# A change to a kernel

A Trainium2 kernel in raw Bass. Each change is traced through the code before it is run; then its result is given, and at the end why.

## The inputs

The reference program's inputs, by name, type and shape:

~~~text
x: float32 [128, 64, 128]
ctx_1024: float32 [128, 64, 128]
mask_BxSxS2_bf0: bool [128, 64, 64]
L0_attn_Wq: float32 [128, 128]
L0_attn_bq: float32 [128]
L0_attn_Wk: float32 [128, 128]
L0_attn_bk: float32 [128]
L0_attn_Wv: float32 [128, 128]
L0_attn_bv: float32 [128]
L0_attn_Wo: float32 [128, 128]
L0_attn_bo: float32 [128]
L0_xattn_Wq: float32 [128, 128]
L0_xattn_Wk: float32 [128, 128]
L0_xattn_Wv: float32 [128, 128]
L0_xattn_Wo: float32 [128, 128]
L0_ffn_W1: float32 [8, 512, 128]
L0_ffn_W2: float32 [8, 128, 512]
L0_ffn_Wr: float32 [8, 128]
~~~

## The kernel

This version passes the check below. Parts that the changes do not touch are left out, as marked.

~~~python
import numpy as np
import concourse.bass as bass
from concourse import mybir
from contextlib import ExitStack
F32, F16, BF16, U8, U32, I32 = (mybir.dt.float32, mybir.dt.float16, mybir.dt.bfloat16, mybir.dt.uint8, mybir.dt.uint32, mybir.dt.int32)
ACT = mybir.ActivationFunctionType
ALU = mybir.AluOpType
AX = mybir.AxisListType
B, S, D = 128, 64, 128
TOK = B * S
P = 128
NT = TOK // P
GT = 4
GTOK = GT * P
G = NT // GT
GB = GTOK // S
# ... lines 17 to 31 stand in the diff
        self.dk = D // heads
        self.quads = heads // 4
        self.nh = self.quads * 2
        self.wq, self.wk, self.wv, self.wo = w
# ... lines 36 to 43 left out
def wait(eng, sem, value):
    if isinstance(value, int) and value <= 0:
        return
    eng.wait_ge(sem, value)
def wait_apart(eng, sem, value, reached, count):
    value = value if isinstance(value, int) else eng.to_reg(value)
    eng.wait_ge(reached, count)
    wait(eng, sem, value)
def first_group(g):
# ... lines 53 to 59 stand in the diff
            return ctx.enter_context(nc.sbuf_tensor(name, shape, dt))
        def sem(name):
            return ctx.enter_context(nc.semaphore(name))
        X = sb("X", [P, NT, D], F32)
        ident = sb("ident", [P, P], F32)
        cst = sb("cst", [P, NX], F32)
# ... lines 66 to 72 left out
        bh = sb("bh", [2, 4 * D], F16)
        bl = sb("bl", [2, 4 * D], F32)
        b2 = sb("b2", [P, 4 * D], F16)
# ... lines 76 to 85 stand in the diff
        cin = [sb(f"cin{i}", [P, GT, D], F32) for i in range(2)]
        cth = [sb(f"cth{i}", [P, GTOK], F16) for i in range(2)]
        ctl = [sb(f"ctl{i}", [P, GTOK], F16) for i in range(2)]
# ... lines 89 to 97 left out
        for la in (SELF, CROSS):
# ... lines 99 to 102 left out
        rc = [sb(f"rc{i}", [P, HB, 4], F32) for i in range(2)]
        at = [sb(f"at{i}", [P, GT, D], F32) for i in range(2)]
        ath = sb("ath", [P, GTOK], F16)
# ... lines 106 to 146 stand in the diff
        mask_done = sem("mask_done")
# ... lines 148 to 165 stand in the diff
            with eng.Fori(1, G // 2 - 1) as j:
                body(2 * j, 0, 2)
                body(2 * j + 1, 1, 2)
# ... lines 169 to 175 left out
        def _(sp):
            sp.dma_start(ident[:], const[:, 0:P]).then_inc(ld_w, 16)
            sp.dma_start(cst[:], const[:, P:P + NX]).then_inc(ld_w, 16)
            sp.dma_start(Wf[:], wstack.rearrange("w p d -> p w d")).then_inc(ld_w, 16)
            sp.dma_start(Wrf[:], wr).then_inc(ld_w, 16)
            sp.dma_start(bf[0:1, :], biases).then_inc(ld_w, 16)
            sp.dma_start(bf[1:2, :], biases).then_inc(ld_w, 16)
            for g in range(2):
                sp.dma_start(X[:, g * GT:(g + 1) * GT, :], x_v[g]).then_inc(ld_x[g], 16)
            with sp.Fori(1, G // 2) as j:
# ... lines 186 to 200 stand in the diff
                    wait_apart(sp, sc["ct"], 2 * j + i - 1, ld_x[i], 16)
                    sp.dma_start(cin[i][:], c_v[bass.ds(2 * j + i, 1)].rearrange("o p t d -> p (o t) d")).then_inc(ld_c[i], 16)
# ... lines 203 to 235 stand in the diff
                        for par in range(2):
                            nc.gpsimd.memset(v[S * jp:S * jp + S, par, :, jp, :, la.dk:la.dk + 1], WS).then_inc(pool_ready, 1)
            def stage(g, i, done, transposed):
                if not isinstance(g, int) or g >= 2:
                    wait_apart(pool, transposed, g - 1, pool_ready, POOL_READY)
                nc.gpsimd.tensor_copy(xs[i][:], X[:, bass.ds(g * GT, GT), :]).then_inc(done, 1)
            def inv_std(g, stats_done, before, done):
                wait_apart(pool, stats_done, g + 1, pool_ready, POOL_READY)
                nc.gpsimd.tensor_scalar(ve[:], mv[:, :, 1], EPS, None, ALU.add).then_inc(var_eps, 1)
                pool.wait_ge(var_eps, before + g + 1)
                nc.gpsimd.tensor_tensor(rstd[:], ve[:], mhalf[:], ALU.pow).then_inc(done, 1)
            def convert(g, i):
                wait_apart(pool, ld_m[i], 16 * (g - i) + 32, pool_ready, POOL_READY)
# ... lines 249 to 254 stand in the diff
                    if not la.cross:
                        wait_apart(pool, ld_x[i], 8 * (g - i) + 16, pool_ready, POOL_READY)
                    stage(g, i, s["xs"], s["xt"])
                    if la.cross:
                        convert(g, i)
                def body(g, i, follow):
                    if follow >= 2:
# ... lines 262 to 267 stand in the diff
                inv_std(G - 1, s["mv"], before, s["rs"])
            pool.wait_ge(pool_ready, POOL_READY)
            attention(SELF, 0)
            pool.wait_ge(sems["self"]["fin"], G)
# ... lines 272 to 277 stand in the diff
                ts = slice(g * GT, (g + 1) * GT)
# ... lines 279 to 304 stand in the diff
                (lh, ll), (rh, rl) = l, r
                nc.tensor.matmul(out_, lh, rh, start=start, stop=False, **kw)
                nc.tensor.matmul(out_, lh, rl, start=False, stop=False, **kw)
                return nc.tensor.matmul(out_, ll, rh, start=False, stop=stop, **kw)
            def attention(la):
                s = sems[la.name]
                us = units(la)
                W = 4 * (la.dk + 1)
                def XT(g, i):
# ... lines 314 to 317 left out
                    m.then_inc(s["xt"], 1)
# ... lines 319 to 325 left out
                def proj(out_, w, r, bias, done):
# ... lines 327 to 329 left out
                    m.then_inc(done, 1)
# ... lines 331 to 340 left out
                def Vp(g, i):
                    pe.wait_ge(s["ql"], g + 1)
                    src = (cth[i], ctl[i]) if la.cross else (xth[i], xtl[i])
# ... lines 344 to 349 left out
                def scores(g, u, i):
                    n = g * la.nh + u
                    quad, half = us[u]
# ... lines 353 to 382 left out
                def values(g, u, i):
                    n = g * la.nh + u
                    quad, half = us[u]
# ... lines 386 to 409 left out
                def body(g, i, follow):
                    first = first_group(g)
# ... lines 412 to 458 left out
            pe.wait_ge(sems["self"]["fin"], G)
            attention(CROSS)
            pe.wait_ge(sems["cross"]["fin"], G)
            pe.wait_ge(prep, PREP)
# ... lines 463 to 480 left out
            pe.wait_ge(r_m, 1)
            for n in range(4):
                nc.tensor.matmul(bank[n][:, 0:PB], tri[:], M16[:, n * PB:(n + 1) * PB], start=True, stop=True)
# ... lines 484 to 528 stand in the diff
            nc.scalar.activation(Wh[:], Wf[:], ACT.Copy, scale=WS).then_inc(wh_done, 1)
            def attention(la):
                s = sems[la.name]
                us = units(la)
                def xh(g, i):
                    act.wait_ge(s["xt"], g + 1)
# ... lines 535 to 538 left out
                def qkh(g, i):
                    act.wait_ge(s["q"], g + 1)
                    nc.scalar.activation(qh[:], M0[:], ACT.Copy, scale=la.qscale).then_inc(s["qh"], 1)
                    act.wait_ge(s["k"], g + 1)
                    nc.scalar.activation(kh[:], M1[:], ACT.Copy, scale=IWS).then_inc(s["kh"], 1)
                def classes(g, i, part):
                    act.wait_ge(s["qh"], g + 1)
                    act.wait_ge(s["kh"], g + 1)
                    for c in part:
                        src, dst, c = (qh, qzh[i], c) if c < 4 else (kh, kzh[i], c - 4)
                        k = la.masks + c + (0 if src is qh else 4)
                        m = nc.scalar.activation(dst[:, :, c, :], src[:].rearrange("p (b s) -> p b s", b=GB), ACT.Copy,
                                                 scale=cst[:, k:k + 1])
# ... lines 552 to 602 left out
            act.wait_ge(pool_ready, POOL_READY)
            attention(SELF)
            attention(CROSS)
            act.wait_ge(sems["cross"]["fin"], G)
            for g in range(G):
                ts = slice(g * GT, (g + 1) * GT)
                act.wait_ge(r_xt, g + 1)
                if g >= 2:
                    act.wait_ge(r_lg, g - 1)
                nc.scalar.activation(xth[g % 2][:], bank[g % 2][:], ACT.Copy).then_inc(r_xh, 1)
# ... lines 613 to 625 stand in the diff
            def link(ins):
                links[0] += 1
                ins.then_inc(prep, 1)
                dve.wait_ge(prep, links[0])
            dve.wait_ge(ld_w, 96)
            dve.wait_ge(pool_ready, POOL_READY)
            dve.wait_ge(wh_done, 1)
# ... lines 633 to 636 left out
            link(nc.vector.tensor_scalar(negI[:], ident[:], -1.0, None, ALU.mult))
            link(nc.vector.tensor_scalar(bh[:], bf[:], WS, None, ALU.mult))
            link(nc.vector.scalar_tensor_tensor(out=bl[:], in0=bf[:], scalar=WS, in1=bh[:], op0=ALU.mult, op1=ALU.subtract))
# ... lines 640 to 651 stand in the diff
                W = 4 * (la.dk + 1)
                def low(dst, psum, high, scale, done):
                    nc.vector.scalar_tensor_tensor(out=dst, in0=psum, scalar=scale, in1=high, op0=ALU.mult, op1=ALU.subtract).then_inc(done, 1)
                def xl(g, i):
                    dve.wait_ge(s["xh"], g + 1)
                    nc.vector.tensor_tensor(xtl[i][:], M0[:], xth[i][:], ALU.subtract).then_inc(s["xl"], 1)
                def cl(g, i):
                    dve.wait_ge(s["ch"], g + 1)
                    nc.vector.tensor_tensor(ctl[i][:], M1[:], cth[i][:], ALU.subtract).then_inc(s["cl"], 1)
# ... lines 661 to 665 left out
                def classes(g, i, part):
                    dve.wait_ge(s["ql"], g + 1)
                    dve.wait_ge(s["klo"], g + 1)
                    for c in part:
                        src, dst, c = (ql, qzl[i], c) if c < 4 else (kl, kzl[i], c - 4)
# ... lines 671 to 679 left out
                def norm(g, u, i):
                    n = g * la.nh + u
                    quad, half = us[u]
# ... lines 683 to 686 left out
                    for c in range(2):
                        for b2_ in range(2):
                            rows = slice(S * c, S * c + S)
                            src = PVB[u % 2][rows, 0:HB * W].rearrange("p (t b j c e) -> p t b j c e", t=HB // 2, b=2, j=2, c=2)[:, :, b2_, :, c, 0:la.dk]
# ... lines 691 to 708 left out
                def body(g, i, follow):
                    first = first_group(g)
# ... lines 711 to 751 left out
            def layer_stats(st_sem, mv_sem, g):
# ... lines 753 to 755 left out
                wait_apart(dve, st_sem, g + 1, prep, PREP)
# ... lines 757 to 759 left out
            def layer_norm(rs_sem, g, dst, done):
                dve.wait_ge(rs_sem, g + 1)
                for t in range(GT):
# ... lines 763 to 770 stand in the diff
                if g >= 2:
                    dve.wait_ge(r_lg, g - 1)
                nc.vector.tensor_tensor(xtl[g % 2][:], bank[g % 2][:], xth[g % 2][:], ALU.subtract).then_inc(r_xl, 1)
            dve.wait_ge(r_lg, G)
# ... lines 775 to 778 left out
            nc.vector.tensor_tensor(lg, lg, each(rt[:, 0]), ALU.subtract).then_inc(r_sub, 1)
            dve.wait_ge(r_ex, 1)
# ... lines 781 to 784 left out
            for k in range(2):
                top, first = rt[:, 3 + k], rt[:, 5 + k]
                link(nc.vector.tensor_reduce(top, prob, AX.X, ALU.max))
                link(nc.vector.tensor_tensor(hot[k], prob, each(top), ALU.is_equal))
                link(nc.vector.tensor_tensor(hot[k], hot[k], rank, ALU.mult))
                link(nc.vector.tensor_reduce(first, hot[k], AX.X, ALU.min))
# ... lines 791 to 829 stand in the diff
            link(nc.vector.memset(ones_c, 1.0))
            link(nc.vector.tensor_copy(nt, bank[4][:, 0:NP]))
            link(nc.vector.tensor_tensor_scan(cum, ones_c, nt, 0.0, ALU.mult, ALU.add))
            link(nc.vector.tensor_tensor(start, cum, nt, ALU.subtract))
            link(nc.vector.scalar_tensor_tensor(out=runs_c, in0=start.unsqueeze(2).to_broadcast([P, NP, NT]), scalar=float(P), in1=runs_c,
                                                op0=ALU.mult, op1=ALU.add))
# ... lines 836 to 898 stand in the diff
    return SLOTS[la.name][what]
def kernel(x, ctx_1024, mask_BxSxS2_bf0, L0_attn_Wq, L0_attn_bq, L0_attn_Wk, L0_attn_bk, L0_attn_Wv, L0_attn_bv, L0_attn_Wo,
           L0_attn_bo, L0_xattn_Wq, L0_xattn_Wk, L0_xattn_Wv, L0_xattn_Wo, L0_ffn_W1, L0_ffn_W2, L0_ffn_Wr):
# ... lines 902 to 906 left out
    wstack = np.stack([np.asarray(w) for w in (
        L0_attn_Wq, L0_attn_Wk, L0_attn_Wv, by_head_pair(L0_attn_Wo, SELF),
        np.asarray(L0_xattn_Wq).T, np.asarray(L0_xattn_Wk).T, np.asarray(L0_xattn_Wv).T, by_head_pair(np.asarray(L0_xattn_Wo).T, CROSS))])
    biases = np.concatenate([np.asarray(b) for b in (L0_attn_bq, L0_attn_bk, L0_attn_bv, L0_attn_bo)]).reshape(1, 4 * D)
    const = np.zeros((P, P + NX), np.float32)
    const[:, 0:P] = np.eye(P)
    for la in (SELF, CROSS):
        head = np.arange(P) // la.dk
        quad, pair, second = head // 4, head % 4 // 2, head % 2
        for c in range(4):
# ... lines 917 to 936 stand in the diff
    feeds, args = {}, []
    for name, a in arrays.items():
        feeds[f"{name}_dram"] = np.ascontiguousarray(a)
        args.append(nc.dram_tensor(f"{name}_dram", a.shape, mybir.dt.from_np(a.dtype), kind="ExternalInput").ap())
    args.append(nc.dram_tensor("out_dram", (B, S, D), F32, kind="ExternalOutput").ap())
    program(nc, *args)
    return run_bass_kernel_spmd(nc, [feeds], core_ids=[0]).results[0]["out_dram"]
~~~

## The check

Each version is built for the chip and then run in the instruction-level simulator with its race detector on. The run must end, and the outputs must be finite and agree with the reference within bounds. A version can fail by a data race, a semaphore race, a deadlock, NaN or inf, wrong values, a read of memory that it has not written, or a refusal by the build. The simulator fills memory that was never written with NaN and refuses most reads of bytes that still belong to an earlier tile. The race detector takes semaphore waits and drains, with what follows from them, as order. Queue order serves between TensorE's matmuls and transposes, except in the row-tile case below; on another engine it does not order a compute instruction's write after an earlier compute instruction's read, whatever the distance. It also counts as data races, when nothing orders them, two engines on one PSUM bank and 32-partition quadrant, reads included; two matmuls from different row tiles of one tiling mode into one bank and quadrant; and two Pool instructions in which different Q7 cores both read or both write the same 16 partitions, the cores being counted from each operand's start partition. A wait on an engine's compute instruction covers its earlier compute instructions. Most reads of SBUF or PSUM bytes last written under another tensor's name are refused, padding included.

## Change 1, to the kernel above

~~~diff
--- before.py
+++ after.py
@@ -17,15 +17,19 @@
 HB = GB // 2
 E, DFF, FC = 8, 512, 4
 EPS = 1e-5
+PIECE = 2 * E * DFF // G
 WS = 64.0
 IWS = 1.0 / WS
 BIG = float(2.0 ** 100)
 PAIRS = [(a, b) for a in range(E) for b in range(a + 1, E)]
 NP = len(PAIRS)
-NTILE = 2 * ((TOK // P + NP - 1 + 1) // 2)
-ROWS = NTILE * P
+NTILE = 4 * ((TOK // P + NP - 1 + 3) // 4)
+NJ = NTILE // 4
 PB = NP // 4 * NT
-NX = 24 + P + E + 3 * NP + 2
+ROW = 2 * D + 8
+RW = ROW // 2
+SEG = 16
+NX = 24 + P + E + 2 * NP + 2 + NJ
 class Layer:
     def __init__(self, name, heads, cross, w):
         self.name, self.cross = name, cross
@@ -53,7 +57,7 @@
     return isinstance(g, int) and g == 0
 def units(layer):
     return [(u // 2, u % 2) for u in range(layer.nh)]
-def program(nc, x, ctx_in, mask, wstack, biases, w1, w2, wr, const, out):
+def program(nc, x, ctx_in, mask, wstack, biases, w12, wr, const, out):
     ctx = ExitStack()
     with ctx:
         def sb(name, shape, dt):
@@ -76,10 +80,8 @@
         ones2 = sb("ones2", [P, GTOK], F16)
         bigI = sb("bigI", [P, P], BF16)
         negI = sb("negI", [P, P], BF16)
-        W1h = sb("W1h", [P, E * DFF], F16)
-        W1l = sb("W1l", [P, E * DFF], F16)
-        W2h = sb("W2h", [P, E * DFF], F16)
-        W2l = sb("W2l", [P, E * DFF], F16)
+        W12 = sb("W12", [P, 4 * E * DFF], F16)
+        W1, W2 = W12[:, 0:2 * E * DFF], W12[:, 2 * E * DFF:]
         wst = sb("wst", [P, E * DFF], F32)
         xth = [sb(f"xth{i}", [P, GTOK], F16) for i in range(2)]
         xtl = [sb(f"xtl{i}", [P, GTOK], F16) for i in range(2)]
@@ -106,41 +108,53 @@
         atl = sb("atl", [P, GTOK], F16)
         xs = [sb(f"xs{i}", [P, GT, D], F32) for i in range(2)]
         z = sb("z", [P, GT, D], F32)
-        z2 = sb("z2", [P, GT, D], F32)
         st = sb("st", [P, GT, 6], F32)
         mv = sb("mv", [P, GT, 2], F32)
         ve = sb("ve", [P, GT], F32)
         mhalf = sb("mhalf", [P, GT], F32)
         rstd = sb("rstd", [P, GT], F32)
-        XTa = sb("XTa", [P, 2 * TOK], F16)
-        xhl = XTa[:].rearrange("p (t c) -> p t c", c=2 * D)
+        XTa = sb("XTa", [P, NT * ROW], F16)
+        xhl = XTa[:].rearrange("p (t c) -> p t c", c=ROW)
+        gates = XTa[:].bitcast(F32).rearrange("p (t c) -> p t c", c=RW)[:, :, D:D + 2]
+        rows_out = XTa[:].bitcast(I32).rearrange("p (t c) -> p t c", c=RW)
+        token = rows_out[:, :, D + 2:RW]
         tri = sb("tri", [P, P], F16)
         M16 = vz["self"][0][:].rearrange("p a n b c e -> p (a n b c e)").bitcast(F16)[:, 0:NP * NT]
         over = sb("over", [P, NP], F16)
         pos = sb("pos", [P, NT], U32)
-        tabw = sb("tabw", [P, 2], I32)
-        blank = sb("blank", [P, 2 * D], F16)
-        xd = nc.dram_tensor("xd", (ROWS, 2 * D), F16).ap()
-        yd = nc.dram_tensor("yd", (ROWS, 2 * D), F32).ap()
+        place = sb("place", [P, NJ + 1], BF16)
+        lot = sb("lot", [P, 2], BF16)
+        tabw = sb("tabw", [P, NJ], I32)
+        blank = sb("blank", [P, RW], I32)
+        xd = nc.dram_tensor("xd", (NTILE * P, RW), I32).ap()
         lg, prob, hot0, hot1 = (wst[:, n * NT * E:(n + 1) * NT * E].rearrange("p (t e) -> p t e", e=E) for n in range(4))
         hot = (hot0, hot1)
         rt = wst[:, 4 * NT * E:4 * NT * E + 7 * NT].rearrange("p (r t) -> p r t", t=NT)
-        yg = [wst[:, o:o + 2 * GTOK].rearrange("p (t k d) -> p t k d", t=GT, k=2) for o in (0, 2560)]
         scr = qz[:].rearrange("p n b c s -> p (n b c s)").bitcast(F32)
         runs, wipe = scr[:, 0:NP * NT], scr[:, NP * NT:2 * NP * NT]
         small = scr[:, 2 * NP * NT:]
+        whl = wst[:, 2 * PIECE:3 * PIECE].bitcast(F16)
+        piece = [wst[:, i * PIECE:(i + 1) * PIECE] for i in range(2)]
+        Xw = X[:].rearrange("p t d -> p (t d)")
+        zr = [Xw[:, n * GTOK:(n + 1) * GTOK].rearrange("p (t d) -> p t d", t=4) for n in range(2)]
+        zo = [Xw[:, 2 * GTOK + n * D:2 * GTOK + (n + 1) * D] for n in range(4)]
+        row = [Xw[:, 3 * GTOK + n * 4 * RW:3 * GTOK + (n + 1) * 4 * RW] for n in range(2)]
+        row16 = [v.bitcast(F16).rearrange("p (t c) -> p t c", c=ROW) for v in row]
+        row_gate = [v.rearrange("p (t c) -> p t c", c=RW)[:, :, D:D + 2] for v in row]
+        row_token = [v.bitcast(U32).rearrange("p (t c) -> p t c", c=RW)[:, :, D + 2] for v in row]
+        dest = sb("dest", [P, 2, 4], U32)
         kzh, kzl = ([XTa[:, n * 4 * GTOK:(n + 1) * 4 * GTOK].rearrange("p (b c s) -> p b c s", b=GB, c=4) for n in (m, m + 1)]
                     for m in (0, 2))
         s32 = pr + [xs[i][:].rearrange("p t d -> p (t d)") for i in range(2)]
         sh = [qh, kh] + xth
         sl = [ql, kl] + xtl
         xt = [q[:].rearrange("p (c r) -> p c r", c=2) for q in cth + ctl]
-        yb = [at[n // 2][:, 2 * (n % 2):2 * (n % 2) + 2, :].rearrange("p k d -> p (k d)") for n in range(4)]
         bank = [ctx.enter_context(nc.psum_tensor(f"bank{i}", [P, 512], F32)) for i in range(8)]
         SC, TB, PVB, M0, M1 = bank[0:2], bank[2:4], bank[4:6], bank[6], bank[7]
         ld_x = [sem("ld_x0"), sem("ld_x1")]
-        ld_w, ld_w1, ld_w2 = sem("ld_w"), sem("ld_w1"), sem("ld_w2")
-        pool_ready, prep, wh_done, w1_split, w2_split = (sem(n) for n in "pool_ready prep wh_done w1_split w2_split".split())
+        ld_w, ld_piece = sem("ld_w"), [sem("ld_piece0"), sem("ld_piece1")]
+        pool_ready, prep, wh_done, w_scaled, w_high, w_low, w_split = (
+            sem(n) for n in "pool_ready prep wh_done w_scaled w_high w_low w_split".split())
         var_eps = sem("var_eps")
         ld_c = [sem("ld_c0"), sem("ld_c1")]
         ld_m = [sem("ld_m0"), sem("ld_m1")]
@@ -148,18 +162,22 @@
         NAMES = ("xs xt xh xl ct ch cl q qh ql k kh klo kl kz v vh s mx inj ex t ph pv rc nm at ah al o zz st mv rs fin").split()
         sems = {la.name: {n: sem(f"{la.name}_{n}") for n in NAMES} for la in (SELF, CROSS)}
         r_xt, r_xh, r_xl, r_lg, r_hr, r_lr = (sem(n) for n in "r_xt r_xh r_xl r_lg r_hr r_lr".split())
-        r_sub, r_ex, r_mk, r_m, r_rank, r_ov, r_nt, r_pos, r_tab, cleared = (sem(n) for n in "r_sub r_ex r_mk r_m r_rank r_ov r_nt r_pos r_tab cleared".split())
-        sent = [sem(f"sent{n}") for n in range(4)]
-        f_h, f_si, f_sl, f_y, f_ev, f_z, f_ac, f_st, f_mv, f_rs, f_fin, stored = (sem(n) for n in (
-            "f_h f_si f_sl f_y f_ev f_z f_ac f_st f_mv f_rs f_fin stored").split())
+        r_sub, r_ex, r_mk, r_m, r_rank, r_ov, r_nt, r_pos, r_lot, r_word, r_tab, r_id, cleared = (sem(n) for n in (
+            "r_sub r_ex r_mk r_m r_rank r_ov r_nt r_pos r_lot r_word r_tab r_id cleared".split()))
+        sent = [sem(f"sent{n}") for n in range(NT // SEG)]
+        f_h, f_si, f_sl, f_y, f_xs, f_id, f_a, f_z, f_st, f_ag, f_rs, f_fin, f_go = (sem(n) for n in (
+            "f_h f_si f_sl f_y f_xs f_id f_a f_z f_st f_ag f_rs f_fin f_go".split()))
         ld_t = [sem(f"ld_t{n}") for n in range(4)]
-        st_y = [sem(f"st_y{n}") for n in range(4)]
-        ld_y = [sem(f"ld_y{n}") for n in range(2)]
+        ld_r = [sem(f"ld_r{n}") for n in range(2)]
+        put = [sem(f"put{n}") for n in range(4)]
+        xd_v = xd.bitcast(F16).rearrange("(n r) c -> n r c", r=2 * P)
+        xd_r = xd.rearrange("(j t p) c -> j p t c", t=4, p=P)
+        out_rows = out.rearrange("b s d -> (b s) d")
         block = ctx.enter_context(nc.Block())
         x_v = x.rearrange("b s d -> (b s) d").rearrange("(g t p) d -> g p t d", t=GT, p=P)
         c_v = ctx_in.rearrange("b s d -> (b s) d").rearrange("(g t p) d -> g p t d", t=GT, p=P)
-        o_v = out.rearrange("b s d -> (b s) d").rearrange("(g t p) d -> g p t d", t=GT, p=P)
         m_v = mask.rearrange("(g b) q k -> g q b k", b=GB)
+        w12_v = w12.rearrange("p (n c) -> n p c", c=PIECE)
         def over_groups(eng, body):
             body(0, 0, G - 1)
             body(1, 1, G - 2)
@@ -186,15 +204,18 @@
                 for i in range(2):
                     wait_apart(sp, ld_x[i], 16 * j, ld_x[i], 16)
                     sp.dma_start(X[:, bass.ds((2 * j + i) * GT, GT), :], x_v[bass.ds(2 * j + i, 1)].rearrange("o p t d -> p (o t) d")).then_inc(ld_x[i], 16)
-            sp.dma_start(wst[:], w1).then_inc(ld_w1, 16)
+            for i in range(2):
+                sp.dma_start(piece[i], w12[:, i * PIECE:(i + 1) * PIECE]).then_inc(ld_piece[i], 16)
             sp.wait_ge(pool_ready, POOL_READY)
-            sp.dma_start(xd.rearrange("(p r) c -> p r c", p=P), blank[:].unsqueeze(1).to_broadcast([P, ROWS // P, 2 * D])).then_inc(cleared, 16)
+            sp.dma_start(xd.rearrange("(p r) c -> p r c", p=P), blank[:].unsqueeze(1).to_broadcast([P, NTILE, RW])).then_inc(cleared, 16)
             for g in range(2):
                 sp.dma_start(cin[g][:], c_v[g]).then_inc(ld_c[g], 16)
                 for c in range(2):
                     sp.dma_start(mraw[g][S * c:S * c + S], m_v[g]).then_inc(ld_m[g], 16)
-            sp.wait_ge(w1_split, 2)
-            sp.dma_start(wst[:], w2).then_inc(ld_w2, 16)
+            with sp.Fori(1, G // 2) as j:
+                for i in range(2):
+                    wait_apart(sp, w_split, 2 * j + i - 1, ld_x[i], 16)
+                    sp.dma_start(piece[i], w12_v[bass.ds(2 * j + i, 1)].rearrange("o p c -> p (o c)")).then_inc(ld_piece[i], 16)
             sc = sems["cross"]
             with sp.Fori(1, G // 2) as j:
                 for i in range(2):
@@ -203,33 +224,39 @@
                     wait_apart(sp, mask_done, 2 * j + i - 1, ld_x[i], 16)
                     for c in range(2):
                         sp.dma_start(mraw[i][S * c:S * c + S], m_v[bass.ds(2 * j + i, 1)].rearrange("o q b k -> q (o b) k")).then_inc(ld_m[i], 16)
-            def load(i):
-                sp.dma_start_transpose(xt[i % 4], xd[i * 2 * P:(i + 1) * 2 * P, :]).then_inc(ld_t[i % 4], 16)
-            def store(i):
-                sp.wait_ge(f_ev, i + 1)
-                sp.dma_start(yd[i * P:(i + 1) * P, :], yb[i % 4]).then_inc(st_y[i % 4], 16)
-            for q in sent:
-                sp.wait_ge(q, 16 * 16)
-            for i in range(4):
-                load(i)
-            for i in range(NTILE):
-                if i % 2 == 1 and i // 2 + 4 < NTILE // 2:
-                    sp.wait_ge(f_h, 2 * i + 2)
-                    load(i // 2 + 4)
-                store(i)
-            for g in range(G):
-                sp.wait_ge(f_fin, g + 1)
-                sp.dma_start(o_v[g], z[:]).then_inc(stored, 16)
-            sp.wait_ge(stored, 16 * G)
+            def load(n, k):
+                sp.dma_start_transpose(xt[k], xd_v[bass.ds(n, 1), :, 0:2 * D].rearrange("o r c -> (o r) c")).then_inc(ld_t[k], 16)
+            def load_rows(j, i):
+                sp.dma_start(row[i].bitcast(I32).rearrange("p (t c) -> p t c", c=RW), xd_r[bass.ds(j, 1)].rearrange("o p t c -> p (o t) c")).then_inc(ld_r[i], 16)
+            def turn(j, i):
+                for m in range(2):
+                    wait_apart(sp, f_h, 8 * j + 4 * m + 4, ld_w, 96)
+                    load(2 * j + m + 4, 2 * i + m)
+                wait_apart(sp, f_z, 4 * j + 4, ld_w, 96)
+                wait_apart(sp, f_id, j + 1, ld_w, 96)
+                load_rows(j + 2, i)
+            for n in range(NT // SEG):
+                sp.wait_ge(sent[n], 16 * SEG)
+            for k in range(2):
+                load(k, k)
+            load_rows(0, 0)
+            for k in range(2, 4):
+                load(k, k)
+            load_rows(1, 1)
+            turn(0, 0)
+            with sp.Fori(0, (NJ - 3) // 2) as j:
+                turn(2 * j + 1, 1)
+                turn(2 * j + 2, 0)
         @block.gpsimd
         def _(pool):
             nc.gpsimd.memset(ones2[:], 1.0).then_inc(pool_ready, 1)
             nc.gpsimd.memset(mhalf[:], -0.5).then_inc(pool_ready, 1)
             nc.gpsimd.memset(b2[:], 0.0).then_inc(pool_ready, 1)
-            nc.gpsimd.memset(blank[:], 0.0).then_inc(pool_ready, 1)
+            nc.gpsimd.memset(blank[:, 0:D + 2], 0).then_inc(pool_ready, 1)
+            nc.gpsimd.memset(blank[:, D + 2:RW], TOK).then_inc(pool_ready, 1)
             zeroed = [nc.gpsimd.memset(v[:].rearrange("p a b c d e -> p (a b c d e)"), 0.0).then_inc(pool_ready, 1)
                       for pair in vz.values() for v in pair]
-            pool.wait_ge(pool_ready, 4 + len(zeroed))
+            pool.wait_ge(pool_ready, 5 + len(zeroed))
             for la in (SELF, CROSS):
                 for v in vz[la.name]:
                     for jp in range(2):
@@ -249,6 +276,17 @@
                 if not isinstance(g, int) or g >= 2:
                     wait_apart(pool, sems["cross"]["s"], (g - 1) * CROSS.nh, pool_ready, POOL_READY)
                 nc.gpsimd.tensor_copy(mbf[i][:], mraw[i][:]).then_inc(mask_done, 1)
+            def split(g, i):
+                high, low = (whl.rearrange("p (c h d) -> p c h d", h=2, d=P)[:, :, n, :] for n in range(2))
+                src = piece[i].rearrange("p (c d) -> p c d", d=P)
+                wait_apart(pool, ld_piece[i], 8 * (g - i) + 16, pool_ready, POOL_READY)
+                nc.gpsimd.tensor_scalar(src, src, WS, None, ALU.mult).then_inc(w_scaled, 1)
+                wait_apart(pool, w_scaled, g + 1, pool_ready, POOL_READY)
+                nc.gpsimd.tensor_copy(high, src).then_inc(w_high, 1)
+                wait_apart(pool, w_high, g + 1, pool_ready, POOL_READY)
+                nc.gpsimd.tensor_tensor(low, src, high, ALU.subtract).then_inc(w_low, 1)
+                wait_apart(pool, w_low, g + 1, pool_ready, POOL_READY)
+                nc.gpsimd.tensor_copy(W12[:, bass.ds(g * 2 * PIECE, 2 * PIECE)], whl).then_inc(w_split, 1)
             def attention(la, before):
                 s = sems[la.name]
                 def ahead(g, i):
@@ -262,6 +300,8 @@
                         ahead(g + 2, i)
                     if not first_group(g):
                         inv_std(g - 1, s["mv"], before, s["rs"])
+                    if not la.cross:
+                        split(g, i)
                 ahead(0, 0)
                 ahead(1, 1)
                 over_groups(pool, body)
@@ -272,6 +312,7 @@
             attention(CROSS, G)
             pool.wait_ge(sems["cross"]["fin"], G)
             nc.gpsimd.memset(wipe, 1.0).then_inc(r_mk, 1)
+            nc.gpsimd.iota(token, pattern=[[P, NT], [0, 2]], base=0, channel_multiplier=1).then_inc(r_id, 1)
             pool.wait_ge(r_mk, 1)
             nc.gpsimd.memset(wipe.rearrange("p (c t) -> p c t", t=NT)[:, :, 0:1], 0.0).then_inc(r_mk, 1)
             for g in range(G):
@@ -279,26 +320,42 @@
                 pool.wait_ge(r_hr, g + 1)
                 nc.gpsimd.tensor_tensor(xhl[:, ts, D:2 * D], X[:, ts, :], xhl[:, ts, 0:D], ALU.subtract).then_inc(r_lr, 1)
             pool.wait_ge(r_lr, G)
+            pool.wait_ge(r_id, 1)
             pool.wait_ge(r_pos, 1)
             pool.wait_ge(cleared, 16)
             for t in range(NT):
+                if t % SEG == 0 and t >= 2 * SEG:
+                    pool.wait_ge(sent[t // SEG - 2], 16 * SEG)
                 nc.gpsimd.indirect_dma_start(out=xd, out_offset=bass.IndirectOffsetOnAxis(ap=pos[:, t:t + 1], axis=0),
-                                             in_=xhl[:, t, :], in_offset=None).then_inc(sent[t // 16], 16)
-            def gather(g):
-                if g >= 2:
-                    pool.wait_ge(f_z, 2 * (g - 2) + 2)
-                for t in range(GT):
-                    n = g * GT + t
-                    nc.gpsimd.indirect_dma_start(out=yg[g % 2][:, t].rearrange("p k d -> p (k d)"), out_offset=None, in_=yd,
-                                                 in_offset=bass.IndirectOffsetOnAxis(ap=pos[:, n:n + 1], axis=0)).then_inc(ld_y[g % 2], 16)
-            for n in range(4):
-                pool.wait_ge(st_y[n], 16 * (NTILE // 4))
-            gather(0)
-            gather(1)
-            for g in range(G):
-                inv_std(g, f_mv, 2 * G, f_rs)
-                if g + 2 < G:
-                    gather(g + 2)
+                                             in_=rows_out[:, t, :], in_offset=None).then_inc(sent[t // SEG], 16)
+            def take(j, i):
+                wait_apart(pool, ld_r[i], 8 * (j - i) + 16, pool_ready, POOL_READY)
+                nc.gpsimd.tensor_tensor(zr[i], row16[i][:, :, 0:D], row16[i][:, :, D:2 * D], ALU.add).then_inc(f_xs, 1)
+                nc.gpsimd.tensor_copy(dest[:, i, :], row_token[i]).then_inc(f_id, 1)
+            def give(j, i, more):
+                inv_std(j, f_ag, 2 * G, f_rs)
+                wait_apart(pool, f_rs, j + 1, pool_ready, POOL_READY)
+                for k in range(4):
+                    if not first_group(j):
+                        wait_apart(pool, put[k], 16 * j, pool_ready, POOL_READY)
+                    nc.gpsimd.tensor_scalar(zo[k], zr[i][:, k, :], mv[:, k, 0:1], rstd[:, k:k + 1], ALU.subtract, ALU.mult).then_inc(f_fin, 1)
+                wait_apart(pool, f_fin, 4 * j + 4, pool_ready, POOL_READY)
+                for k in range(4):
+                    nc.gpsimd.indirect_dma_start(out=out_rows, out_offset=bass.IndirectOffsetOnAxis(ap=dest[:, i, k:k + 1], axis=0), in_=zo[k],
+                                                 in_offset=None, bounds_check=TOK - 1, oob_is_err=False, engine_sem=f_go).then_inc(put[k], 16)
+                if more:
+                    wait_apart(pool, f_go, 4 * j + 4, pool_ready, POOL_READY)
+                    take(j + 2, i)
+            take(0, 0)
+            take(1, 1)
+            give(0, 0, True)
+            with pool.Fori(0, (NJ - 3) // 2) as j:
+                give(2 * j + 1, 1, True)
+                give(2 * j + 2, 0, True)
+            give(NJ - 2, 1, False)
+            give(NJ - 1, 0, False)
+            for k in range(4):
+                pool.wait_ge(put[k], 16 * NJ)
         @block.tensor
         def _(pe):
             def three(out_, l, r, start=True, stop=True, last_inc=None, **kw):
@@ -484,45 +541,65 @@
                 nc.tensor.matmul(bank[4 + n][:, 0:PB], ones2[:, 0:P], M16[:, n * PB:(n + 1) * PB], start=True, stop=True).then_inc(r_rank, 1)
             pe.wait_ge(r_ov, 1)
             nc.tensor.matmul(bank[4][:, 0:NP], ones2[:, 0:P], over[:], start=True, stop=True).then_inc(r_nt, 1)
-            H, Y = bank[0:6], bank[6:8]
-            base = {}
-            def cols(n, f):
-                return bass.ds(base[n] + f * P, P)
-            def up(i, k):
-                n = 2 * i + k
-                base[n] = pe.value_load(tabw[i:i + 1, k:k + 1], min_val=0, max_val=(E - 1) * DFF)
-                if n % 4 == 0:
-                    pe.wait_ge(ld_t[i // 2 % 4], 16 * (i // 8 + 1))
-                if n >= 6:
-                    pe.wait_ge(f_si, n - 5)
-                r = slice(i % 2 * P, i % 2 * P + P)
+            pe.wait_ge(r_lot, 1)
+            nc.tensor.matmul(bank[5][0:1, 0:NJ], lot[:, 0:1], place[:, 0:NJ], start=True, stop=True).then_inc(r_word, 1)
+            H, Y = bank[0:4], bank[4:8]
+            pairs = pe.alloc_register("pairs")
+            def load_word(j):
+                return pe.value_load(tabw[0:1, bass.ds(j, 1)], min_val=0, max_val=E ** 8 - 1)
+            def carried():
+                return pe.snap(pairs, min_val=0, max_val=E ** 8 - 1)
+            def offsets(word, k):
+                return [pe.snap(word // E ** (2 * k + 1 - e) % E * (2 * DFF)) for e in range(2)]
+            def up(q, e, base):
+                r = slice(q % 2 * P, q % 2 * P + P)
                 for f in range(FC):
-                    w = cols(n, f)
-                    m = three(H[n % 6][:, f * P:(f + 1) * P], (W1h[:, w], W1l[:, w]), (xt[i // 2 % 4][:, 0, r], xt[i // 2 % 4][:, 1, r]),
-                              start=f == 0, skip_group_check=True)
+                    w = base[e] + f * 2 * P
+                    m = three(H[(2 * q + e) % 4][:, f * P:(f + 1) * P], (W1[:, bass.ds(w, P)], W1[:, bass.ds(w + P, P)]),
+                              (xt[q // 2][:, 0, r], xt[q // 2][:, 1, r]), start=f == 0, skip_group_check=True)
                 m.then_inc(f_h, 1)
-            def down(i, k):
-                n = 2 * i + k
-                pe.wait_ge(f_sl, n + 1)
-                if k == 0 and i >= 2:
-                    pe.wait_ge(f_ev, i - 1)
+            def down(i, q, e, base):
+                n = (2 * q + e) % 4
+                pe.wait_ge(f_sl, 2 * i + e + 1)
+                if e == 0 and not (isinstance(i, int) and i < 4):
+                    pe.wait_ge(f_z, i - 3)
                 for f in range(FC):
-                    w = cols(n, f)
-                    q = slice(f * P, (f + 1) * P)
-                    m = three(Y[i % 2][:, k * P:(k + 1) * P], (sh[n % 4][:, q], sl[n % 4][:, q]), (W2h[:, w], W2l[:, w]),
-                              start=k == 0 and f == 0, stop=k == 1 and f == FC - 1, skip_group_check=True)
-                if k == 1:
+                    w = base[e] + f * 2 * P
+                    c = slice(f * P, (f + 1) * P)
+                    m = three(Y[q % 4][:, e * P:(e + 1) * P], (sh[n][:, c], sl[n][:, c]), (W2[:, bass.ds(w, P)], W2[:, bass.ds(w + P, P)]),
+                              start=e == 0 and f == 0, stop=e == 1 and f == FC - 1, skip_group_check=True)
+                if e == 1:
                     m.then_inc(f_y, 1)
-            pe.wait_ge(r_tab, 2)
-            pe.wait_ge(w1_split, 2)
-            pe.wait_ge(w2_split, 2)
-            up(0, 0)
-            up(0, 1)
-            for i in range(NTILE):
-                for k in range(2):
-                    if i + 1 < NTILE:
-                        up(i + 1, k)
-                    down(i, k)
+            def turn(j, half, word, last):
+                base = offsets(word, 0)
+                for k in range(4):
+                    i, q, follow = 4 * j + k, 4 * half + k, not (last and k == 3)
+                    if k == 3 and follow:
+                        word = carried()
+                    if follow:
+                        ahead = offsets(word, (k + 1) % 4)
+                        if k % 2 == 1:
+                            pe.wait_ge(ld_t[(q + 1) // 2 % 4], 8 * (j - half) + 16 * ((q + 1) // 8) + 16)
+                    for e in range(2):
+                        if follow:
+                            up((q + 1) % 8, e, ahead)
+                        if k == 1 and e == 0 and not last:
+                            pe.reg_mov(pairs, load_word(j + 1))
+                        down(i, q, e, base)
+                    base = ahead
+            pe.wait_ge(r_tab, 1)
+            pe.wait_ge(w_split, G)
+            word = load_word(0)
+            pe.wait_ge(ld_t[0], 16)
+            first = offsets(word, 0)
+            for e in range(2):
+                up(0, e, first)
+            turn(0, 0, word, False)
+            with pe.Fori(0, (NJ - 3) // 2) as j:
+                turn(2 * j + 1, 1, carried(), False)
+                turn(2 * j + 2, 0, carried(), False)
+            turn(NJ - 2, 1, carried(), False)
+            turn(NJ - 1, 0, carried(), True)
         @block.scalar
         def _(act):
             act.wait_ge(ld_w, 96)
@@ -613,13 +690,14 @@
                 nc.scalar.activation(xhl[:, ts, 0:D], X[:, ts, :], ACT.Copy).then_inc(r_hr, 1)
             act.wait_ge(r_sub, 1)
             nc.scalar.activation(prob, lg, ACT.Exp).then_inc(r_ex, 1)
-            for n in range(2 * NTILE):
-                act.wait_ge(f_h, n + 1)
-                if n >= 4:
-                    act.wait_ge(f_sl, n - 3)
-                    act.wait_ge(f_y, n // 2 - 1)
-                nc.scalar.activation(s32[n % 4][:], bank[n % 6][:], ACT.Silu, scale=IWS)
-                nc.scalar.activation(sh[n % 4][:], bank[n % 6][:], ACT.Silu, scale=IWS).then_inc(f_si, 1)
+            def four(j):
+                for n in range(8):
+                    act.wait_ge(f_h, 8 * j + n + 1)
+                    nc.scalar.activation(s32[n % 4][:], bank[n % 4][:], ACT.Silu, scale=IWS)
+                    nc.scalar.activation(sh[n % 4][:], bank[n % 4][:], ACT.Silu, scale=IWS).then_inc(f_si, 1)
+            four(0)
+            with act.Fori(1, NJ) as j:
+                four(j)
         @block.vector
         def _(dve):
             links = [0]
@@ -640,12 +718,8 @@
             link(nc.vector.tensor_scalar(bf[:], bl[:], ident[0:2, 1:2], None, ALU.mult))
             link(nc.vector.scalar_tensor_tensor(out=b2[0:2, :], in0=bh[:], scalar=ident[0:2, 0:1], in1=bf[:], op0=ALU.mult, op1=ALU.add))
             link(nc.vector.tensor_copy(tri[:], cst[:, 24:24 + P]))
+            link(nc.vector.tensor_copy(place[:, 0:NJ], cst[:, NX - NJ:NX]))
             assert links[0] == PREP
-            def split_w(dst_h, dst_l, ready, done):
-                dve.wait_ge(ready, 16)
-                nc.vector.tensor_scalar(dst_h[:], wst[:], WS, None, ALU.mult).then_inc(done, 1)
-                dve.wait_ge(done, 1)
-                nc.vector.scalar_tensor_tensor(out=dst_l[:], in0=wst[:], scalar=WS, in1=dst_h[:], op0=ALU.mult, op1=ALU.subtract).then_inc(done, 1)
             def attention(la):
                 s = sems[la.name]
                 us = units(la)
@@ -763,8 +837,6 @@
                     m = nc.vector.tensor_scalar(dst[:, t, :], z[:, t, :], mv[:, t, 0:1], rstd[:, t:t + 1], ALU.subtract, ALU.mult)
                 m.then_inc(done, 1)
             attention(SELF)
-            split_w(W1h, W1l, ld_w1, w1_split)
-            split_w(W2h, W2l, ld_w2, w2_split)
             attention(CROSS)
             for g in range(G):
                 dve.wait_ge(r_xh, g + 1)
@@ -791,39 +863,37 @@
                 link(nc.vector.tensor_tensor(hot[k], rank, each(first), ALU.is_equal))
                 if k == 0:
                     link(nc.vector.scalar_tensor_tensor(out=prob, in0=hot[k], scalar=-2.0, in1=prob, op0=ALU.mult, op1=ALU.add))
-            pow2 = cst[:, 24 + P:24 + P + E]
-            code, step_a, step_b = (cst[:, 24 + P + E + n * NP:24 + P + E + (n + 1) * NP] for n in range(3))
-            lane, lane_rows = (cst[:, 24 + P + E + 3 * NP + n:24 + P + E + 3 * NP + n + 1] for n in range(2))
+            o = 24 + P
+            pow2, code, step = cst[:, o:o + E], cst[:, o + E:o + E + NP], cst[:, o + E + NP:o + E + 2 * NP]
+            lane, lane_rows = (cst[:, o + E + 2 * NP + n:o + E + 2 * NP + n + 1] for n in range(2))
             link(nc.vector.tensor_tensor(lg, hot[0], hot[1], ALU.add))
             link(nc.vector.tensor_tensor(lg, lg, pow2.unsqueeze(1).to_broadcast([P, NT, E]), ALU.mult))
             link(nc.vector.tensor_reduce(rt[:, 0], lg, AX.X, ALU.add))
-            chosen = M16.rearrange("p (c t) -> p c t", t=NT)
-            nc.vector.tensor_tensor(chosen, rt[:, 0].unsqueeze(1).to_broadcast([P, NP, NT]),
+            nc.vector.tensor_tensor(M16.rearrange("p (c t) -> p c t", t=NT), rt[:, 0].unsqueeze(1).to_broadcast([P, NP, NT]),
                                     code.unsqueeze(2).to_broadcast([P, NP, NT]), ALU.is_equal).then_inc(r_m, 1)
             dve.wait_ge(r_m, 1)
             link(nc.vector.tensor_tensor(rt[:, 0], rt[:, 3], rt[:, 4], ALU.add))
             link(nc.vector.reciprocal(rt[:, 1], rt[:, 0]))
             for k in range(2):
                 link(nc.vector.scalar_tensor_tensor(out=rt[:, 3 + k], in0=rt[:, 3 + k], scalar=IWS, in1=rt[:, 1], op0=ALU.mult, op1=ALU.mult))
-            up_, down_ = rt[:, 0], rt[:, 1]
-            link(nc.vector.tensor_tensor(up_, rt[:, 5], rt[:, 6], ALU.is_lt))
-            link(nc.vector.tensor_tensor(down_, rt[:, 5], rt[:, 6], ALU.is_gt))
-            for k, (p, q) in enumerate(((up_, down_), (down_, up_))):
+            before, after = rt[:, 0], rt[:, 1]
+            link(nc.vector.tensor_tensor(before, rt[:, 5], rt[:, 6], ALU.is_lt))
+            link(nc.vector.tensor_tensor(after, rt[:, 5], rt[:, 6], ALU.is_gt))
+            for k, (p, q) in enumerate(((before, after), (after, before))):
                 link(nc.vector.tensor_tensor(lg[:, :, k], rt[:, 3], p, ALU.mult))
                 link(nc.vector.tensor_tensor(lg[:, :, 2 + k], rt[:, 4], q, ALU.mult))
             for k in range(2):
-                link(nc.vector.tensor_tensor(rt[:, 5 + k], lg[:, :, k], lg[:, :, 2 + k], ALU.add))
+                link(nc.vector.tensor_tensor(gates[:, :, k], lg[:, :, k], lg[:, :, 2 + k], ALU.add))
             dve.wait_ge(r_mk, 2)
             for n in range(4):
                 b = slice(n * PB, (n + 1) * PB)
                 dve.wait_ge(r_rank, n + 1)
                 link(nc.vector.tensor_tensor_scan(runs[:, b], wipe[:, b], bank[4 + n][:, 0:PB], 0.0, ALU.mult, ALU.add))
             runs_c = runs.rearrange("p (c t) -> p c t", t=NT)
-            link(nc.vector.tensor_scalar(over[:], runs_c[:, :, NT - 1], lane_rows, None, ALU.is_gt))
+            nc.vector.tensor_scalar(over[:], runs_c[:, :, NT - 1], lane_rows, None, ALU.is_gt).then_inc(r_ov, 1)
+            dve.wait_ge(r_ov, 1)
             for n in range(4):
                 b = slice(n * PB, (n + 1) * PB)
-                nc.vector.tensor_tensor(runs[:, b], runs[:, b], bank[4 + n][:, 0:PB], ALU.subtract).then_inc(r_ov, 1)
-                dve.wait_ge(r_ov, n + 1)
                 link(nc.vector.tensor_tensor(runs[:, b], runs[:, b], bank[n][:, 0:PB], ALU.add))
             dve.wait_ge(r_nt, 1)
             nt, cum, start, ones_c = (small[:, n * NP:(n + 1) * NP] for n in range(4))
@@ -836,63 +906,61 @@
             link(nc.vector.tensor_tensor(runs, runs, M16, ALU.mult))
             link(nc.vector.tensor_reduce(rt[:, 0], runs.rearrange("p (c t) -> p t c", t=NT), AX.X, ALU.add))
             nc.vector.tensor_copy(pos[:], rt[:, 0]).then_inc(r_pos, 1)
-            past, part = nt, start
+            past = nt
             link(nc.vector.tensor_scalar(past, cum, lane, None, ALU.is_le))
-            for k, step in enumerate((step_a, step_b)):
-                link(nc.vector.tensor_tensor(part, past, step, ALU.mult))
-                link(nc.vector.tensor_reduce(rt[:, 1, k:k + 1], part, AX.X, ALU.add))
-            for k in range(2):
-                nc.vector.tensor_scalar(tabw[:, k:k + 1], rt[:, 1, k:k + 1], float(DFF), float(k * DFF), ALU.mult, ALU.add).then_inc(r_tab, 1)
-            def low(n):
-                dve.wait_ge(f_si, n + 1)
-                if n >= 4:
-                    dve.wait_ge(f_y, n // 2 - 1)
+            link(nc.vector.tensor_tensor(past, past, step, ALU.mult))
+            link(nc.vector.tensor_reduce(rt[:, 1, 0:1], past, AX.X, ALU.add))
+            nc.vector.tensor_scalar(lot[:, 0:1], rt[:, 1, 0:1], 1.0, None, ALU.add).then_inc(r_lot, 1)
+            dve.wait_ge(r_word, 1)
+            nc.vector.tensor_copy(tabw[0:1, :], bank[5][0:1, 0:NJ]).then_inc(r_tab, 1)
+            def low(j, n):
+                dve.wait_ge(f_si, 8 * j + n + 1)
                 nc.vector.tensor_tensor(sl[n % 4][:], s32[n % 4][:], sh[n % 4][:], ALU.subtract).then_inc(f_sl, 1)
-            def evict(i):
-                dve.wait_ge(f_y, i + 1)
-                if i >= 4:
-                    dve.wait_ge(st_y[i % 4], 16 * (i // 4))
-                nc.vector.tensor_copy(yb[i % 4], bank[6 + i % 2][:, 0:2 * D]).then_inc(f_ev, 1)
-            for i in range(NTILE):
-                low(2 * i)
-                low(2 * i + 1)
-                if i > 0:
-                    evict(i - 1)
-            evict(NTILE - 1)
-            def combine(g):
-                dve.wait_ge(ld_y[g % 2], 64 * (g // 2 + 1))
-                if g > 0:
-                    dve.wait_ge(f_fin, g)
-                for k in range(2):
+            def mix(i, q, e):
+                if e == 0:
+                    dve.wait_ge(f_y, i + 1)
+                else:
+                    dve.wait_ge(f_a, i + 1)
+                z4 = zr[q // 4][:, q % 4, :]
+                nc.vector.scalar_tensor_tensor(out=z4, in0=bank[4 + q % 4][:, e * P:(e + 1) * P], scalar=row_gate[q // 4][:, q % 4, e:e + 1],
+                                               in1=z4, op0=ALU.mult, op1=ALU.add).then_inc(f_z if e else f_a, 1)
+            def spread(i, q):
+                dve.wait_ge(f_z, i + 1)
+                nc.vector.bn_stats(st[:, q % 4, :], zr[q // 4][:, q % 4, :]).then_inc(f_st, 1)
+            def moments(j):
+                wait_apart(dve, f_st, 4 * j + 4, prep, PREP)
+                for k in range(4):
+                    m = nc.vector.bn_aggr(mv[:, k, :], st[:, k, :])
+                m.then_inc(f_ag, 1)
+            def turn(j, half):
+                start = first_group(j)
+                for k in range(4):
+                    i, q = 4 * j + k, 4 * half + k
+                    low(j, 2 * k)
+                    low(j, 2 * k + 1)
                     if k == 1:
-                        dve.wait_ge(f_z, 2 * g + 1)
-                    for t in range(GT):
-                        n = g * GT + t
-                        m = nc.vector.scalar_tensor_tensor(out=z2[:, t, :], in0=yg[g % 2][:, t, k], scalar=rt[:, 5 + k, n:n + 1],
-                                                           in1=(z2[:, t, :] if k else X[:, n, :]), op0=ALU.mult, op1=ALU.add)
-                    m.then_inc(f_z, 1)
-            def out_norm(g):
-                dve.wait_ge(f_z, 2 * g + 2)
-                for t in range(GT):
-                    m = nc.vector.bn_stats(st[:, t, :], z2[:, t, :])
-                m.then_inc(f_st, 1)
-                dve.wait_ge(f_st, g + 1)
-                for t in range(GT):
-                    m = nc.vector.bn_aggr(mv[:, t, :], st[:, t, :])
-                m.then_inc(f_mv, 1)
-            def out_fin(g):
-                if g > 0:
-                    dve.wait_ge(stored, g * 16)
-                dve.wait_ge(f_rs, g + 1)
-                for t in range(GT):
-                    m = nc.vector.tensor_scalar(z[:, t, :], z2[:, t, :], mv[:, t, 0:1], rstd[:, t:t + 1], ALU.subtract, ALU.mult)
-                m.then_inc(f_fin, 1)
-            for g in range(G):
-                combine(g)
-                out_norm(g)
-                out_fin(g)
-POOL_READY = 4 + 4 * 4 + 4
-PREP = 10
+                        dve.wait_ge(f_xs, j + 1)
+                    if k > 0 or not start:
+                        mix(i - 1, (q + 7) % 8, 0)
+                    if k == 2 and not start:
+                        dve.wait_ge(f_ag, j)
+                    if k > 1 or not start:
+                        spread(i - 2, (q + 6) % 8)
+                    if k > 0 or not start:
+                        mix(i - 1, (q + 7) % 8, 1)
+                    if k == 1 and not start:
+                        moments(j - 1)
+            turn(0, 0)
+            with dve.Fori(0, (NJ - 1) // 2) as j:
+                turn(2 * j + 1, 1)
+                turn(2 * j + 2, 0)
+            mix(NTILE - 1, 3, 0)
+            spread(NTILE - 2, 2)
+            mix(NTILE - 1, 3, 1)
+            spread(NTILE - 1, 3)
+            moments(NJ - 1)
+POOL_READY = 5 + 4 * 4 + 4
+PREP = 11
 SLOTS = {"self": {"QK": 0, "V": 1, "AT": 1, "O": 2, "XT": 3},
          "cross": {"QK": 0, "V": 2, "AT": 3, "O": 4, "XT": 5, "CT": 6}}
 def slot(la, what):
@@ -917,20 +985,21 @@
             const[:, P + la.masks + c] = 2 * (quad // 2) + second == c
             const[:, P + la.masks + 4 + c] = 2 * (quad % 2) + pair == c
     const[:, P + 16:P + 24] = np.arange(E) - E
-    const[:, P + 24:2 * P + 24] = np.triu(np.ones((P, P)), 1)
+    const[:, P + 24:2 * P + 24] = np.triu(np.ones((P, P)), 1) - 1
+    o = 2 * P + 24
     first, second = (np.array([pair[n] for pair in PAIRS]) for n in range(2))
-    o = 2 * P + 24
     const[:, o:o + E] = 2.0 ** np.arange(E)
     const[:, o + E:o + E + NP] = 2.0 ** first + 2.0 ** second
-    const[:, o + E + NP:o + E + 2 * NP] = np.append(np.diff(first), 0)
-    const[:, o + E + 2 * NP:o + E + 3 * NP] = np.append(np.diff(second), 0)
-    const[:, o + E + 3 * NP] = np.arange(P)
-    const[:, o + E + 3 * NP + 1] = np.arange(P) * P
+    const[:, o + E + NP:o + E + 2 * NP] = np.append(np.diff(E * first + second), 0)
+    const[:, o + E + 2 * NP] = np.arange(P)
+    const[:, o + E + 2 * NP + 1] = np.arange(P) * P
+    lanes = np.arange(NTILE)
+    const[lanes, P + NX - NJ + lanes // 4] = float(E) ** (2 * (lanes % 4))
     arrays = {
         "x": np.asarray(x), "ctx_in": np.asarray(ctx_1024), "mask": np.asarray(mask_BxSxS2_bf0),
         "wstack": wstack, "biases": biases,
-        "w1": np.asarray(L0_ffn_W1).reshape(E * DFF, D).T,
-        "w2": np.asarray(L0_ffn_W2).reshape(E, D, FC, P).transpose(3, 0, 2, 1).reshape(P, E * FC * D),
+        "w12": np.concatenate([np.asarray(L0_ffn_W1).reshape(E * DFF, D).T,
+                               np.asarray(L0_ffn_W2).reshape(E, D, FC, P).transpose(3, 0, 2, 1).reshape(P, E * FC * D)], axis=1),
         "wr": np.asarray(L0_ffn_Wr).T, "const": const,
     }
     nc = bacc.Bacc("TRN2", target_bir_lowering=False, num_devices=1)
~~~

### Trace

1. Hunks in order.
   - Constants: PIECE, NTILE, NJ, ROW, RW, SEG, NX.
   - Signature: `w12` replaces w1/w2.
   - Buffers: W12, wider XTa, `gates`, `token`, `place`, `lot`, one-row `tabw`, int32 `blank` and `xd`. Views `zr`, `zo`, `row` lie in X; `piece` and `whl` lie in wst; `dest` is new. z2, yd and yg go.
   - Semaphores: ld_piece, w_*, r_lot, r_word, r_id, f_*, ld_r, put.
   - SP: piece loads, looped transposes, row loads.
   - Pool: memsets, `split`, iota, wider scatter, `take`, `give`.
   - PE: word matmul, looped up/down on banks 0-3 and 4-7.
   - ACT: looped Silu without the f_sl/f_y waits.
   - DVE: place copy, no split_w, gates, ranks without the subtraction, word table, mix/spread/moments.
   - Host: tri minus 1, steps, place, w12.

2. Sizes. TOK=8192, NT=64, G=16, PIECE=512, NP=28. NTILE=4*(94//4)=92, NJ=23. Worst tile need is 64+27=91. ROW=264, RW=132. X views end at 1536+1056=2592 of 8192 columns. kz views end at 8192 of 16896. W12 is 32 KiB, as the four old arrays were.

3. Do the rank numbers survive the missing subtraction? tri[k,m] is 0 for k<m and -1 otherwise, so the product is minus the count at k>=m. The inclusive scan plus that is the exclusive rank. `over` uses the inclusive total before the adds. PE overwrites bank 4 only after r_ov, and its scan is linked before that. Correct.

4. Is the packed word exact? `lot` holds 8a+b, at most 55, exact in BF16. `place` holds 1, 64, 4096, 262144. The sum stays below 2^24, exact in fp32. Lanes 92-127 have zero place and a written lot. `word // E ** (2 * k + 1 - e) % E` gives a, then b, and times 1024 matches four blocks of 256 columns. Bank 5 is rewritten after r_lot, after its scan.

5. Split. Piece g is loaded after w_split >= g-1, which is split(g-2). ld_piece asks 16 for g=0, 32 for g=2, 32 for g=3. May `high` in split(g+1) overwrite whl while split(g)'s last copy reads it? The wait on w_scaled >= g+2 is on a later Pool instruction and covers that copy. Closed. The wst routing writes come after cross attention, whose rs waits cover the splits.

6. Rows. High, low, gates (fp32 columns 128-129) and token (130-131) fill all 132 words. blank is fully written by two memsets, and POOL_READY=5+16+4 matches. Iota gives p+128t, the token number of X[p,t]. Scatter waits for r_lr, r_id, r_pos (after the gates) and cleared. sent reaches 256 each.

7. SP loop. turn(0,0), then ten trips of two, reaches turn(20,0), loading n=44,45 and rows 22: all 46 and 23. Slot reuse waits for f_h 8j+4m+4, exactly the two tiles of that slot. Row reuse waits for f_z 4j+4 and f_id j+1, covering gate, token and half reads.

8. PE and ACT. Are the dropped ACT waits replaced? Up unit n=2i+2 follows down(i-1,1), which waited f_sl>=2i, so low(n-4) is done; for n=2i+3, down(i,0) waited f_sl>=2i+1. Down of unit n-4 is also earlier on PE. ACT gets this through f_h. Y bank reuse waits f_z>=i-3, freeing tile i-4. ld_t values: j=0,k=3 slot 2 asks 16; j=1,k=3 slot 0 asks 8*0+16+16=32, its second load. Correct.

9. DVE statistics, `st`. In turn(j), k=0 and k=1 write st 2 and 3 of group j-1, then moments(j-1) runs. At k=2 the wait f_ag>=j precedes writing st 0. The counts agree.

10. Pool side. give(j) waits f_ag j+1, then f_rs, then writes zo after put[k]>=16j. f_fin>=4j+4 comes before the next rstd or zr write. f_go guards dest before take(j+2). Padding rows carry 8192, beyond TOK-1, and real rows are unique.

11. `mv` has a single buffer. Pool reads it in give(j): `ve[:], mv[:, :, 1]` and `mv[:, k, 0:1]`. DVE writes it in `nc.vector.bn_aggr(mv[:, k, :], st[:, k, :])`. What orders moments(j+1) after give(j)?
   - First: moments(1) runs in turn(2) after `dve.wait_ge(f_xs, j + 1)`, f_xs>=3. The third take is take(2), issued in give(0) after its zo work, so it covers the reads.
   - Middle: moments(10) is in turn(11), f_xs>=12, take(11) in give(9). Closed.
   - Last in a turn: moments(21) in turn(22), f_xs>=23, take(22) in give(20). Closed.
   - Tail: after turn(22) come mix(91), spread(90), mix, spread(91), moments(22). It must follow give(21), which runs with `more` False and makes no take.

12. Does any other wait carry give(21) to DVE? The tail waits are f_y 92, f_a 92, f_z 91 and 92, and f_st 92; moments itself uses `wait_apart(dve, f_st, 4 * j + 4, prep, PREP)`. PE waits f_sl, f_z and ld_t. ACT waits f_h. SP's last turn(20) waits f_id>=21, made before give(21). Nobody but Pool waits on f_fin, f_rs, put or var_eps in this phase. give(21) starts after f_ag>=22 from moments(21), which bounds only its start. So Pool's reads of mv for group 21 and DVE's writes for group 22 are unordered. The removed out_fin made DVE wait on f_rs and read mv itself.

13. Liveness elsewhere: take(j) needs rows j, loaded after f_z>=4j-4, reached in DVE turn(j-1) k=0, before DVE needs f_xs at turn(j) k=1. No cycle appears.

14. Weighing. The mv hazard exists on every schedule, since no chain of waits joins the two. In time Pool probably finishes long before, so values would likely be right, but the detector goes by order. Smaller doubts are the builder's handling of the strided transpose source and of `engine_sem`, which the printed code does not settle. The forecast is a data race on mv between moments(NJ-1) and give(NJ-2).

Verdict before the run: it fails with a data race (chance of passing: 8 in 100).

### Result

The version failed with a data race.

~~~text
RaceCondition: Single-core race (core 0)
WRITE(dest) without proper synchronization with prior op READ(dest) that updates put0 to 16, but this WRITE only waited on put0 >= 0.
Prior Instruction I-879 :  PL DMACopy out=[dt.float32@out_dram_set:[[128, 8192], [1, 128]]] in=[dt.float32@X_set+1024:[[8192, 128], [1, 128]], dt.uint32@dest_set:[[8, 128], [1, 1]], R[Pool_val_8191_877]] queue=qPoolDynamic mode=Copy oob_is_err=False cce_op=AluOpType.bypass single_packet=False ant_dge_precooked=False  update:S[put0]+=16 update:S[f_go]++1
Current Instruction I-894 :  PL TensorCopy out=[dt.uint32@dest_set:[[8, 128], [1, 4]]] in=[dt.uint32@X_set+1666:[[8192, 128], [132, 4]]]  update:S[f_id]++1
~~~

## Trying a fix

The message sets the prior I-879, the `indirect_dma_start` of give(0) with k=0 (`zo[0]` at X+1024, offsets in `dest[:, 0, 0:1]`), against the current I-894, the `dest` copy of take(2) reading `row_token[0]` at 1536+130=1666. The DMA's read of `dest` ends at put0=16, while the copy waited on put0>=0. The change's wait on `f_go` before `take(j + 2, i)` orders no completion of that read, so step 10's guard is not one. The k=1 to 3 DMAs have the same gap. A repair can make take(j+2) wait for put[k]>=16j+16 for all four; waiting there keeps the two-slot `dest`. The separate fault of steps 11 and 12 also needs a wait: give(21) reads `mv` beside moments(22), and f_fin>=4*(NJ-1)=88 orders them.

~~~diff
--- before.py
+++ after.py
@@ -345,5 +345,6 @@
                                                  in_offset=None, bounds_check=TOK - 1, oob_is_err=False, engine_sem=f_go).then_inc(put[k], 16)
                 if more:
-                    wait_apart(pool, f_go, 4 * j + 4, pool_ready, POOL_READY)
+                    for k in range(4):
+                        wait_apart(pool, put[k], 16 * j + 16, pool_ready, POOL_READY)
                     take(j + 2, i)
             take(0, 0)
@@ -959,4 +960,5 @@
             mix(NTILE - 1, 3, 1)
             spread(NTILE - 1, 3)
+            dve.wait_ge(f_fin, 4 * (NJ - 1))
             moments(NJ - 1)
 POOL_READY = 5 + 4 * 4 + 4
~~~

Each offset column is now rewritten only after the full completion count of the DMA that reads it, and moments(22) follows the last `mv` read of give(21). No cycle arises: put needs only DMAs already issued, and give(21) needs f_ag 22 from moments(21), already issued. `f_go` still counts but nobody waits on it. The added register waits in the Pool loop and later loop trips, which the first message hid, are the remaining risk. Chance of passing: 66 in 100.

The patched version passed the check.

The run confirms that the two hunks together pass; the patched version was not run on a chip. The `put[k]` waits cure the reported fault. They give up an overlap: all of `take(j + 2, i)`, its add into `zr[i]` included, now waits for the four scatters, though only the `dest` copy needs it. The `f_fin` wait follows from the order in the code, but no run tested it alone, so its need is not proven.

## Why change 1 failed

The deciding rule can be read from the message: for the checker, an `engine_sem` increment, here of `f_go`, does not release the offsets that the DMA reads. Before the change the offsets lay in `pos`, which is written once and never rewritten. Whether a chip would be harmed is not settled by these runs. The Trainium skill's DMA page makes only the full 16 the sign that a DMA's data has landed.

The trace in hindsight. The outcome was reached by another cause. Step 10 passed over the reported pair with "f_go guards dest before take(j+2)"; in fact the checker wants `put`. Step 14 left `engine_sem` as a smaller doubt; the result settles it for the checker. Steps 11 and 12 decided the forecast on `mv`. Recounted, their waits hold: nothing in the failing version orders `moments(22)` after the reads of `give(21)`. No message shows that race, so it stays a likely second fault. The patched version lacks it, as its last `moments` follows a wait on `f_fin` for 88, four from each of the 22 calls `give(0)` to `give(21)`.

To carry over. When a loop reuses the offset buffer of an indirect DMA, look for a wait on that DMA's completion semaphore before the rewrite, and do not take an `engine_sem` increment as an order that this checker accepts for the offsets that the DMA reads.
